# A change to a kernel

A Trainium2 kernel in raw Bass. Each change is traced through the code before it is run; then its result is given, and at the end why.

## The inputs

The reference program's inputs, by name, type and shape:

~~~text
L0_attn_x: float32 [8, 256, 128]
L0_attn_W_q: float32 [128, 128]
L0_attn_W_k: float32 [128, 128]
L0_attn_W_v: float32 [128, 128]
L0_attn_W_o: float32 [128, 128]
L0_ffn_gate_w: float32 [8, 128]
L0_ffn_shared_gate: float32 [256, 128]
L0_ffn_shared_up: float32 [256, 128]
L0_ffn_shared_down: float32 [128, 256]
L0_ffn_r_gate: float32 [8, 256, 128]
L0_ffn_r_up: float32 [8, 256, 128]
L0_ffn_r_down: float32 [8, 128, 256]
~~~

## The kernel

This version passes the check below. Parts that the changes do not touch are left out, as marked.

~~~python
from contextlib import ExitStack
import concourse.bass as bass
from concourse import mybir
from concourse.alu_op_type import AluOpType as ALU
import numpy as np
ACT = mybir.ActivationFunctionType
AX = mybir.AxisListType
F32 = mybir.dt.float32
BF16 = mybir.dt.bfloat16
I32 = mybir.dt.int32
U32 = mybir.dt.uint32
P = 128
D = 128
B, L = 8, 256
H, DH = 16, 8
F = 256
E = 8
N = B * L
TILES = N // P
CHUNK = 4
CHUNKS = TILES // CHUNK
SLOT_TILES = TILES + E - 1
LOAD = 4
LOADS = -(-SLOT_TILES // LOAD)
EPS = 1e-5
KROWS = 64
MCOL = 6 * DH
QUADS = H // 4
def build(nc, x_in, wqkv_in, wo_in, wgate_in, shgu_in, shdn_in, rgu_in, rdn_in, tab_in, tabb_in, out):
    ctx = ExitStack()
    with ctx:
        def sb(name, shape, dt):
            return ctx.enter_context(nc.sbuf_tensor(name, shape, dt))
        def sem(name):
            return ctx.enter_context(nc.semaphore(name))
        def sems(name, n):
            return [sem(f"{name}{i}") for i in range(n)]
        x = sb("x", [P, TILES, D], F32)
# ... lines 39 to 44 left out
        rdn = sb("rdn", [P, E * 2 * D], F32)
        tab = sb("tab", [P, TAB_COLS], F32)
        tabb = sb("tabb", [P, TABB_COLS], BF16)
        ident = tab[:, 0:P]
        cos = tab[:, P:P + 512].rearrange("p (t n) -> p t n", t=2)
        sin = tab[:, P + 512:P + 1024].rearrange("p (t n) -> p t n", t=2)
        o = P + 1024
        steps128 = tab[:, o:o + 16]
        before = tab[:, o + 16:o + 80].rearrange("p (e f) -> p e f", e=E)
        eminus8 = tab[:, o + 80:o + 88]
        tile_no = tab[:, o + 88:o + 88 + SLOT_TILES]
        identb = tabb[:, 0:P]
        upper = tabb[:, P:2 * P]
        onesb = tabb[:, 2 * P:3 * P]
        stats = sb("stats", [P, TILES, 6], F32)
        meanvar = sb("meanvar", [P, TILES, 2], F32)
        rstd = sb("rstd", [P, TILES], F32)
        neghalf = sb("neghalf", [P, TILES], F32)
        xn = sb("xn", [P, TILES, D], F32)
        xnT = sb("xnT", [D, N], F32)
        lgT = sb("lgT", [P, 512], F32)
# ... lines 66 to 72 left out
        score = sb("score", [P, TILES], F32)
# ... lines 74 to 77 left out
        estart = sb("estart", [P, E], F32)
        estart128 = sb("estart128", [P, E], F32)
        eend = sb("eend", [P, E], F32)
        slot8 = sb("slot8", [P, TILES, E], F32)
        slotf = sb("slotf", [P, TILES], F32)
        slot = sb("slot", [P, TILES], U32)
        ended = sb("ended", [1, SLOT_TILES, E], F32)
        expertf = sb("expertf", [1, SLOT_TILES], F32)
        expert = sb("expert", [1, SLOT_TILES], I32)
        xs = sb("xs", [P, TILES, D], F32)
        sgate = sb("sgate", [P, 2, 512], F32)
        sh = sb("sh", [P, 2, 2, 512], F32)
        xg = sb("xg", [P, LOADS * LOAD, D], F32)
        xgs = sb("xgs", [P, 2, D], F32)
        xgT = sb("xgT", [P, 2, P], F32)
        rsg = sb("rsg", [P, 2, F], F32)
        rh = sb("rh", [P, 2, F], F32)
        rhT = sb("rhT", [P, 2, 2, P], F32)
        ys = sb("ys", [P, SLOT_TILES, D], F32)
        yg = xs
        xs_dram = nc.dram_tensor("xs_sorted", (SLOT_TILES * P, D), F32, kind="Internal").ap()
        ys_dram = nc.dram_tensor("ys_sorted", (SLOT_TILES * P, D), F32, kind="Internal").ap()
        stats2 = sb("stats2", [P, 2, 6], F32)
        meanvar2 = sb("meanvar2", [P, 2, 2, 2], F32)
        rstd2 = sb("rstd2", [P, 2, 2], F32)
        xn2 = sb("xn2", [P, 2, 2, D], F32)
        xnT2 = sb("xnT2", [D, 2, L], F32)
        rc = sb("rc", [P, 2, 2 * D], F32)
        rs = sb("rs", [P, 2, 2 * D], F32)
        rot = sb("rot", [P, 2, 2 * D], F32)
        rem = sb("rem", [P, 2, 2 * D], F32)
# ... lines 109 to 115 left out
        probs = sb("probs", [P, 8, 2 * L], F32)
        pvs = sb("pvs", [P, 2, L], F32)
        rden = sb("rden", [P, 16, 2], F32)
        oatt = sb("oatt", [P, 2, D], F32)
        oT = sb("oT", [D, L], F32)
        bank = [ctx.enter_context(nc.psum_tensor(f"bank{i}", [P, 512], F32)) for i in range(8)]
        work, sbank, stbank, pvbank = bank[0:2], bank[2:4], bank[4:7], bank[7]
        x_loaded = sems("x_loaded", CHUNKS)
        tab_loaded, shw_loaded, rw_loaded, aw_loaded = (sem(n) for n in ("tab_loaded", "shw_loaded", "rw_loaded", "aw_loaded"))
        consts_set, zeros_set, zeros_stored = sem("consts_set"), sem("zeros_set"), sem("zeros_stored")
        ln_stats, ln_rstd, xn_ready = sem("ln_stats"), sem("ln_rstd"), sem("xn_ready")
        xT_filled, xT_copied = sem("xT_filled"), sem("xT_copied")
        lgT_filled, lgT_copied, lg_filled, lg_copied = (sem(n) for n in ("lgT_filled", "lgT_copied", "lg_filled", "lg_copied"))
        top_ready, tanh_ready, score_ready, onehot_ready = (sem(n) for n in ("top_ready", "tanh_ready", "score_ready", "onehot_ready"))
        rank_filled, slot_ready, xs_ready, scattered = (sem(n) for n in ("rank_filled", "slot_ready", "xs_ready", "scattered"))
        expert_ready = sem("expert_ready")
        sg_filled, su_filled, ssilu, sh_ready, sy_filled, sy_added = (sem(n) for n in ("sg_filled", "su_filled", "ssilu", "sh_ready", "sy_filled", "sy_added"))
        xg_loaded = sems("xg_loaded", LOADS)
        xgs_ready = sem("xgs_ready")
        gT_filled, gT_copied, gu_filled, rsilu, rh_ready = (sem(n) for n in ("gT_filled", "gT_copied", "gu_filled", "rsilu", "rh_ready"))
        hT_filled, hT_copied, ry_filled, ys_ready, ys_stored = (sem(n) for n in ("hT_filled", "hT_copied", "ry_filled", "ys_ready", "ys_stored"))
        gathered = sems("gathered", TILES)
        ffn_added, out_stored = sem("ffn_added"), sem("out_stored")
        waited = sem("waited")
        dve_step, pool_step = sem("dve_step"), sem("pool_step")
        uses = ["back", "qa", "ka", "mb", "oT", "wo", "xT", "qb", "kb", "ma"]
        lag = dict(back=-1, qa=1, ka=1, mb=0, oT=-1, wo=-1, xT=3, qb=1, kb=1, ma=1)
        filled = {n: sem("filled_" + n) for n in uses + ["qkv0", "qkv1"]}
        emptied = {n: sem("emptied_" + n) for n in uses + ["qkv0", "qkv1"]}
        a_stats, a_rstd, a_xn = sem("a_stats"), sem("a_rstd"), sem("a_xn")
        roped, rotated, part1, rem_ready, part2, part3, vx_ready = (sem(n) for n in ("roped", "rotated", "part1", "rem_ready", "part2", "part3", "vx_ready"))
        s_filled, s_reduced, m_split = sem("s_filled"), sem("s_reduced"), sem("m_split")
        st_filled, exp_done, pv_done, pv_copied = sem("st_filled"), sem("exp_done"), sem("pv_done"), sem("pv_copied")
        o_ready = sem("o_ready")
        def wait_apart(eng, s, value):
            eng.wait_ge(s, value)
            if not isinstance(value, int):
                eng.sem_inc(waited, 1)
        class Steps:
            def __init__(self, eng, s):
                self.eng, self.s, self.n, self.moved = eng, s, 0, 0
            def link(self, ins):
                ins.then_inc(self.s, 1)
                self.n += 1
                wait_apart(self.eng, self.s, self.n + self.moved)
            def loop(self, i, start, step, body, per, turns):
                first = self.n
                self.moved = (i - start) * (per // step)
                body()
                assert self.n == first + per, self.n - first
                self.n, self.moved = first + per * turns, 0
        PAR = 2
        FIRST_LOOPED, END_LOOPED = 2, B - 3 - (B - 3 - 2) % PAR
        class Turn:
            def __init__(self, i, u, looped):
                self.i, self.u, self.v, self.looped = i, u, 1 - u, looped
                has = lambda k: looped or 0 <= i + k < B
                self.e, self.m, self.pr, self.nx, self.f = (has(k) for k in (0, 1, 2, 3, -1))
            def from_(self, first):
                return self.looped or self.i >= first
        HH = H // 2
        def st_bank(u, h):
            return (h + u) % 3
        def st_before(u, h):
            return next(d for d in range(1, H) if st_bank(u if d <= h else 1 - u, (h - d) % H) == st_bank(u, h))
        def attention(eng, turn, steps=None, per=0):
            for i in range(-3, FIRST_LOOPED):
                turn(Turn(i, i % PAR, False))
            with eng.Fori(FIRST_LOOPED // PAR, END_LOOPED // PAR) as w:
                i = w * PAR
                def body():
                    for k in range(PAR):
                        turn(Turn(i + k, k, True))
                if steps is None:
                    body()
                else:
                    steps.loop(i, FIRST_LOOPED, PAR, body, per, (END_LOOPED - FIRST_LOOPED) // PAR)
            for i in range(END_LOOPED, B + 1):
                turn(Turn(i, i % PAR, False))
        GROUP = 4
        RLOOP = (3, SLOT_TILES - 4 - (SLOT_TILES - 7) % GROUP, GROUP)
        def routed(eng, turn, load=None):
            def group(j0, turns, has):
                experts = load(j0, turns) if load else None
                for k in range(turns):
                    turn(j0 + k, (RLOOP[0] + k) % 2, has(k), *([experts, k] if load else []))
            there = lambda j0: lambda k: lambda d: 0 <= j0 + k + d < SLOT_TILES
            group(-1, RLOOP[0] + 1, there(-1))
            with eng.Fori(*RLOOP) as j:
                group(j, GROUP, lambda k: lambda d: True)
            group(RLOOP[1], SLOT_TILES + 1 - RLOOP[1], there(RLOOP[1]))
        block = ctx.enter_context(nc.Block())
        @block.sync
        def _(sp):
            xv = x_in.rearrange("(c i p) d -> c p i d", p=P, i=CHUNK)
            sp.dma_start(x[:, 0:CHUNK, :], xv[0]).then_inc(x_loaded[0], 16)
            sp.dma_start(tab[:], tab_in).then_inc(tab_loaded, 16)
            sp.dma_start(tabb[:], tabb_in).then_inc(tab_loaded, 16)
            for c in range(1, CHUNKS):
                sp.dma_start(x[:, c * CHUNK:(c + 1) * CHUNK, :], xv[c]).then_inc(x_loaded[c], 16)
            sp.dma_start(wgate[:], wgate_in).then_inc(shw_loaded, 16)
            sp.dma_start(shgu[:], shgu_in).then_inc(shw_loaded, 16)
            sp.dma_start(shdn[:], shdn_in).then_inc(shw_loaded, 16)
            sp.wait_ge(zeros_set, 1)
            sp.dma_start(xs_dram.rearrange("(j p) d -> p j d", p=P), xg[:, 0:SLOT_TILES, :]).then_inc(zeros_stored, 16)
            sp.dma_start(rgu[:], rgu_in).then_inc(rw_loaded, 16)
            sp.dma_start(rdn[:], rdn_in).then_inc(rw_loaded, 16)
            sp.dma_start(wqkv[:], wqkv_in).then_inc(aw_loaded, 16)
            sp.dma_start(wo[:], wo_in).then_inc(aw_loaded, 16)
            for n in range(2):
                sp.wait_ge(scattered, 16 * TILES * (n + 1))
                for k in range(LOADS):
                    j0, j1 = k * LOAD, min((k + 1) * LOAD, SLOT_TILES)
                    sp.dma_start(xg[:, j0:j1, :], xs_dram[j0 * P:j1 * P, :].rearrange("(j p) d -> p j d", p=P)).then_inc(xg_loaded[k], 16)
                with sp.Fori(0, SLOT_TILES) as j:
                    sp.wait_ge(ys_ready, j + (n * SLOT_TILES + 1))
                    sp.dma_start(ys_dram[bass.ts(j, P), :], ys[:, bass.ds(j, 1), :].rearrange("p a d -> p (a d)")).then_inc(ys_stored, 16)
            ov = out.rearrange("(c i p) d -> c p i d", p=P, i=CHUNK)
            for c in range(CHUNKS):
                sp.wait_ge(ffn_added, TILES + (c + 1) * CHUNK)
                sp.dma_start(ov[c], x[:, c * CHUNK:(c + 1) * CHUNK, :]).then_inc(out_stored, 16)
            sp.wait_ge(out_stored, 16 * CHUNKS)
        @block.gpsimd
        def _(pool):
            g = nc.gpsimd
            st = Steps(pool, pool_step)
            g.memset(neghalf[:], -0.5).then_inc(consts_set, 1)
            pool.wait_ge(consts_set, 1)
            def ffn_rstd(n):
                for c in range(CHUNKS):
                    pool.wait_ge(ln_stats, n * CHUNKS + c + 1)
                    s = slice(c * CHUNK, (c + 1) * CHUNK)
                    st.link(g.tensor_scalar_add(rstd[:, s], meanvar[:, s, 1], EPS))
                    g.tensor_tensor(rstd[:, s], rstd[:, s], neghalf[:, s], ALU.pow).then_inc(ln_rstd, 1)
                    if n == 0 and c == 1:
                        g.memset(xg[:], 0.0).then_inc(zeros_set, 1)
            def scatter(n):
                pool.wait_ge(slot_ready, n + 1)
                if n == 0:
                    pool.wait_ge(zeros_stored, 16)
                for i in range(TILES):
                    pool.wait_ge(xs_ready, n * TILES + i + 1)
                    g.indirect_dma_start(
                        xs_dram, bass.IndirectOffsetOnAxis(ap=slot[:, i:i + 1], axis=0), xs[:, i, :], None,
                        bounds_check=SLOT_TILES * P - 1, oob_is_err=False).then_inc(scattered, 16)
            def stage(n):
                r = n * SLOT_TILES
                for k in range(LOADS):
                    pool.wait_ge(xg_loaded[k], 16 * (n + 1))
                def one(j, u):
                    if not isinstance(j, int) or j >= 2 or n:
                        wait_apart(pool, gT_filled, j + (r - 1))
                    g.tensor_copy(xgs[:, u, :], xg[:, bass.ds(j, 1), :].rearrange("p a d -> p (a d)")).then_inc(xgs_ready, 1)
                one(0, 0)
                one(1, 1)
                with pool.Fori(2, SLOT_TILES - SLOT_TILES % 2, 2) as j:
                    one(j, 0)
                    one(j + 1, 1)
                if SLOT_TILES % 2:
                    one(SLOT_TILES - 1, 0)
            def gather(n):
                pool.wait_ge(ys_stored, 16 * SLOT_TILES * (n + 1))
                for i in range(TILES):
                    g.indirect_dma_start(
                        yg[:, i, :], None, ys_dram, bass.IndirectOffsetOnAxis(ap=slot[:, i:i + 1], axis=0),
                        bounds_check=SLOT_TILES * P - 1, oob_is_err=False).then_inc(gathered[i], 16)
            ffn_rstd(0)
            for u in range(2):
                g.memset(kT[u][:].bitcast(F32), 0.0).then_inc(consts_set, 1)
                g.memset(vx[u][:], 0.0).then_inc(consts_set, 1)
                g.memset(parts[u][:].bitcast(F32), 0.0).then_inc(consts_set, 1)
            pool.wait_ge(consts_set, 7)
            for u in range(2):
                v5 = vx[u][:].rearrange("p t (f s g) c -> p (t f) s g c", f=2, s=2)
                for s_ in range(2):
                    g.memset(v5[:, :, s_, :, 16 + s_:17 + s_], 1.0).then_inc(consts_set, 1)
                g.memset(parts[u][:, :, 1, :, MCOL:MCOL + 3], 1.0).then_inc(consts_set, 1)
            scatter(0)
            stage(0)
            gather(0)
            def turn(T):
                i, u, v = T.i, T.u, T.v
                def split_max(half):
                    w, h0, unit = (u, HH, 2 * i + 1) if half == 0 else (v, 0, 2 * i + 2)
                    wait_apart(pool, s_reduced, 8 * unit + 8)
                    m = negmax[:, w, :, h0:h0 + HH]
                    mc = [parts[w][:, :, 0, h0:h0 + HH, MCOL + k] for k in range(3)]
                    st.link(g.tensor_copy(mc[0], m))
                    st.link(g.tensor_tensor(mrem[:], m, mc[0], ALU.subtract))
                    st.link(g.tensor_copy(mc[1], mrem[:]))
                    g.tensor_tensor(mc[2], mrem[:], mc[1], ALU.subtract).then_inc(m_split, 1)
                def rotate(t):
                    if t == 0:
                        if T.from_(0):
                            wait_apart(pool, filled["mb"], i + 1)
                        g.memset(parts[u][:, :, 0, :, MCOL:MCOL + 3], 0.0)
                    wait_apart(pool, roped, 2 * (i + 2) + t + 1)
                    g.tensor_tensor(rot[:, t, :], rc[:, t, :], rs[:, t, :], ALU.add).then_inc(rotated, 1)
                def remainder(t):
                    wait_apart(pool, part1, 2 * (i + 2) + t + 1)
                    r3 = lambda a: a[:, t, :].rearrange("p (q h d) -> p (q h) d", q=2, h=H)
                    flat = parts[u][:, t].rearrange("p q h c -> p (q h) c")
                    g.tensor_tensor(r3(rem), r3(rot), flat[:, :, 2 * DH:3 * DH], ALU.subtract).then_inc(rem_ready, 1)
                def third(t):
                    wait_apart(pool, part2, 2 * (i + 2) + t + 1)
                    for q, at in ((0, 3), (1, 0)):
                        ins = g.tensor_tensor(
                            parts[u][:, t, q, :, at * DH:(at + 1) * DH], rem[:, t, q * D:(q + 1) * D].rearrange("p (h d) -> p h d", h=H),
                            parts[u][:, t, q, :, 5 * DH:6 * DH], ALU.subtract)
                    ins.then_inc(part3, 1)
                def values(t):
                    vs = vstage[:, v, t, :].rearrange("p (f s g d) -> p f s g d", f=2, s=2, g=4)
                    vd = vx[v][:, t].rearrange("p (f s g) c -> p f s g c", f=2, s=2)
                    for k in range(2):
                        ins = g.tensor_copy(vd[:, :, k, :, k * DH:(k + 1) * DH], vs[:, :, k])
                    if t == 1:
                        ins.then_inc(vx_ready, 1)
                if T.m:
                    wait_apart(pool, emptied["qkv1"], i + 2)
                    if T.from_(1):
                        wait_apart(pool, pv_done, 4 * i)
                    values(0)
                    values(1)
                if T.e:
                    split_max(0)
                if T.pr:
                    rotate(0)
                    rotate(1)
                if T.nx:
                    wait_apart(pool, a_stats, i + 4)
                    st.link(g.tensor_scalar_add(rstd2[:, v, :], meanvar2[:, v, :, 1], EPS))
                    g.tensor_tensor(rstd2[:, v, :], rstd2[:, v, :], neghalf[:, 0:2], ALU.pow).then_inc(a_rstd, 1)
                if T.pr:
                    remainder(0)
                    remainder(1)
                    third(0)
                if T.m:
                    split_max(1)
                if T.pr:
                    third(1)
            attention(pool, turn, st, 2 * (1 + 6))
            ffn_rstd(1)
            scatter(1)
            stage(1)
            gather(1)
        @block.scalar
        def _(act):
            a = nc.scalar
            def ffn(n):
                for c in range(CHUNKS):
                    act.wait_ge(xT_filled, n * CHUNKS + c + 1)
                    a.copy(xnT[:, c * 512:(c + 1) * 512], bank[c % 2][:]).then_inc(xT_copied, 1)
                def silu(c):
                    act.wait_ge(sg_filled, n * CHUNKS + c + 1)
                    if n * CHUNKS + c:
                        act.wait_ge(sh_ready, n * CHUNKS + c)
                    for k in range(2):
                        ins = a.activation(sgate[:, k, :], bank[2 + k][:], ACT.Silu)
                        ins.then_inc(ssilu, 1)
                silu(0)
                act.wait_ge(top_ready, n + 1)
                a.activation(tanh_half[:], top[:], ACT.Tanh, scale=0.5).then_inc(tanh_ready, 1)
                act.wait_ge(score_ready, n + 1)
                for i in range(TILES):
                    a.activation(xs[:, i, :], xn[:, i, :], ACT.Copy, scale=score[:, i:i + 1]).then_inc(xs_ready, 1)
                for c in range(1, CHUNKS):
                    silu(c)
                r = n * SLOT_TILES
                def copy_gT(j, u):
                    act.wait_ge(gT_filled, j + (r + 1))
                    a.copy(xgT[:, u, :], bank[u][:, 0:P]).then_inc(gT_copied, 1)
                def turn(j, u, has):
                    if has(1):
                        act.wait_ge(gu_filled, j + (r + 2))
                        if not isinstance(j, int) or j >= 1:
                            act.wait_ge(rh_ready, j + r)
                        a.activation(rsg[:, 1 - u, :], bank[3 - u][:, 0:F], ACT.Silu).then_inc(rsilu, 1)
                    if has(3):
                        copy_gT(j + 3, 1 - u)
                    if has(0):
                        act.wait_ge(hT_filled, j + (r + 1))
                        if not isinstance(j, int) or j >= 2 or n:
                            act.wait_ge(ry_filled, j + (r - 1))
                        a.copy(rhT[:, u, :, :].rearrange("p k s -> p (k s)"), bank[4 + u][:, 0:2 * P]).then_inc(hT_copied, 1)
                copy_gT(0, 0)
                copy_gT(1, 1)
                routed(act, turn)
            def turn(T):
                i, u, v = T.i, T.u, T.v
                def exponentials(h):
                    act.wait_ge(st_filled, 16 * i + h + 1)
                    if T.from_(1) or h >= 8:
                        act.wait_ge(pv_done, 4 * i + (h // 4 - 1))
                    a.activation(probs[:, h % 8, :], stbank[st_bank(u, h)][:], ACT.Exp, scale=float(DH) ** -0.5).then_inc(exp_done, 1)
                def copy_keys(half):
                    name = ("ka", "kb")[half]
                    act.wait_ge(filled[name], i + 2)
                    src = work[uses.index(name) % 2][:].bitcast(BF16).rearrange("p (r s) -> p r s", r=4)
                    for k in range(2):
                        ins = a.copy(kT[v][64 * k:64 * k + 64, 4 * half:4 * half + 4, k, :], src[64 * k:64 * k + 64])
                    ins.then_inc(emptied[name], 1)
                def part(t, rows, src, into, ready, done):
                    act.wait_ge(ready, 2 * (i + 2) + t + 1)
                    if ready is rotated and T.from_(0):
                        act.wait_ge(filled["mb"], i + 1)
                    for q in range(2):
                        part_of = src[:, t, q * D:(q + 1) * D].rearrange("p (h d) -> p h d", h=H)
                        dst = parts[u][:, t, q, :, 0:MCOL].rearrange("p h (s d) -> p h s d", s=6)[:, :, into[q], :]
                        ins = a.copy(dst, part_of.unsqueeze(2).to_broadcast([P, H, rows, DH]))
                    ins.then_inc(done, 1)
                first = lambda t: part(t, 3, rot, (slice(0, 6, 2), slice(1, 4)), rotated, part1)
                second = lambda t: part(t, 2, rem, (slice(1, 6, 4), slice(4, 6)), rem_ready, part2)
                for half in range(2):
                    for s_ in range(HH):
                        if T.e:
                            exponentials(HH * half + s_)
                        if (half, s_) == (0, 1) and T.f:
                            act.wait_ge(pv_done, 4 * i)
                            a.copy(pvs[:].rearrange("p f s -> p (f s)"), pvbank[:]).then_inc(pv_copied, 1)
                        if (half, s_) == (1, 2) and T.f:
                            act.wait_ge(filled["oT"], i)
                            a.copy(oT[:], work[0][:, 0:L]).then_inc(emptied["oT"], 1)
                        if (half, s_) == (1, 7) and T.nx:
                            act.wait_ge(filled["xT"], i + 4)
                            a.copy(xnT2[:, v, :], work[0][:, 0:L]).then_inc(emptied["xT"], 1)
                        if half and T.pr:
                            if s_ < 2:
                                first(s_)
                            if s_ in (3, 4):
                                second(s_ - 3)
                    if T.m:
                        copy_keys(half)
# ... lines 448 to 451 left out
        def _(dve):
            v_ = nc.vector
            st = Steps(dve, dve_step)
            def normalise(o_, x_, mv, r_):
                return v_.tensor_scalar(o_, x_, mv, r_, ALU.subtract, ALU.mult)
            def ffn(n):
                def ln(c):
                    dve.wait_ge(ln_rstd, n * CHUNKS + c + 1)
                    for i in range(c * CHUNK, (c + 1) * CHUNK):
                        ins = normalise(xn[:, i, :], x[:, i, :], meanvar[:, i, 0:1], rstd[:, i:i + 1])
                        ins.then_inc(xn_ready, 1)
                for c in range(CHUNKS):
                    if n == 0:
                        dve.wait_ge(x_loaded[c], 16)
                    else:
                        dve.wait_ge(emptied["wo"], 2 * c + 2)
                    for i in range(c * CHUNK, (c + 1) * CHUNK):
                        ins = v_.bn_stats(stats[:, i, :], x[:, i, :])
                    st.link(ins)
                    for i in range(c * CHUNK, (c + 1) * CHUNK):
                        ins = v_.bn_aggr(meanvar[:, i, :], stats[:, i, :])
                    ins.then_inc(ln_stats, 1)
                    if c:
                        ln(c - 1)
                ln(CHUNKS - 1)
                dve.wait_ge(lgT_filled, n + 1)
                v_.tensor_copy(lgT[:], bank[7][:]).then_inc(lgT_copied, 1)
                dve.wait_ge(lg_filled, n + 1)
                src = bank[0][:].rearrange("p (c g k) -> p g c k", c=4, g=4)[:, :, :, 0:E]
                st.link(v_.tensor_copy(lg[:].rearrange("p (g c) e -> p g c e", g=4), src))
                lg_all = lambda a_: a_[:].unsqueeze(2).to_broadcast([P, TILES, E])
                v_.tensor_reduce(top[:], lg[:], AX.X, ALU.max).then_inc(top_ready, 1)
                dve.wait_ge(top_ready, n + 1)
                st.link(v_.tensor_tensor(is_top[:], lg[:], lg_all(top), ALU.is_equal))
                em8 = eminus8.unsqueeze(1).to_broadcast([P, TILES, E])
                st.link(v_.tensor_tensor(is_top[:], is_top[:], em8, ALU.mult))
                st.link(v_.tensor_reduce(first_top[:], is_top[:], AX.X, ALU.min))
                st.link(v_.tensor_tensor(onehot[:], em8, lg_all(first_top), ALU.is_equal))
                v_.tensor_copy(onehotb[:], onehot[:]).then_inc(onehot_ready, 1)
                dve.wait_ge(tanh_ready, n + 1)
                v_.tensor_scalar(score[:], tanh_half[:], 0.5, 0.5, ALU.mult, ALU.add).then_inc(score_ready, 1)
                def shared_hidden(c):
                    k0 = n * CHUNKS + c
                    dve.wait_ge(ssilu, 2 * k0 + 2)
                    dve.wait_ge(su_filled, k0 + 1)
                    if k0 >= 2:
                        dve.wait_ge(sy_filled, k0 - 1)
                    st.link(v_.tensor_tensor(sh[:, c % 2, 0, :], sgate[:, 0, :], bank[4][:], ALU.mult))
                    v_.tensor_tensor(sh[:, c % 2, 1, :], sgate[:, 1, :], bank[5][:], ALU.mult).then_inc(sh_ready, 1)
                def shared_add(c):
                    dve.wait_ge(sy_filled, n * CHUNKS + c + 1)
                    s = slice(c * CHUNK, (c + 1) * CHUNK)
                    xc = x[:, s, :].rearrange("p i d -> p (i d)")
                    v_.scalar_tensor_tensor(out=xc, in0=bank[6][:], scalar=0.5, in1=xc, op0=ALU.mult, op1=ALU.add).then_inc(sy_added, 1)
                dve.wait_ge(rank_filled, n + 1)
                rank = bank[7][:, 0:(TILES + 1) * E].rearrange("p (i e) -> p i e", e=E)
                st.link(v_.tensor_copy(total[:], rank[:, TILES, :]))
# ... lines 509 to 516 left out
                st.link(v_.tensor_reduce(slotf[:], slot8[:], AX.X, ALU.add))
                v_.tensor_copy(slot[:], slotf[:]).then_inc(slot_ready, 1)
                st.link(v_.tensor_tensor(eend[:], estart[:], etiles[:], ALU.add))
                st.link(v_.tensor_tensor(ended[:], eend[0:1, :].unsqueeze(1).to_broadcast([1, SLOT_TILES, E]),
# ... lines 521 to 530 left out
                def turn(j, u, has):
                    if has(1):
                        dve.wait_ge(rsilu, j + (r + 2))
                        if not isinstance(j, int) or j >= 1 or n:
                            dve.wait_ge(hT_filled, j + r)
                        v_.tensor_tensor(rh[:, 1 - u, :], rsg[:, 1 - u, :], bank[3 - u][:, F:2 * F], ALU.mult).then_inc(rh_ready, 1)
                    if has(-1):
                        dve.wait_ge(ry_filled, j + r)
                        v_.tensor_copy(ys[:, bass.ds(j - 1, 1), :].rearrange("p a d -> p (a d)"), bank[6 + (1 - u)][:, 0:D]).then_inc(ys_ready, 1)
                routed(dve, turn)
                if n:
                    add_experts(n, 0, TILES)
            def add_experts(n, i0, i1):
                if i0 == 0:
                    dve.wait_ge(sy_added, CHUNKS * (n + 1))
                for i in range(i0, i1):
                    dve.wait_ge(gathered[i], 16 * (n + 1))
                    v_.scalar_tensor_tensor(out=x[:, i, :], in0=yg[:, i, :], scalar=0.5, in1=x[:, i, :], op0=ALU.mult, op1=ALU.add).then_inc(ffn_added, 1)
            def turn(T):
                i, u, v = T.i, T.u, T.v
                def copy_queries(name):
                    w, seq = (u, i) if name == "mb" else (v, i + 1)
                    h0 = 0 if name[1] == "a" else 4
                    dve.wait_ge(filled[name], seq + 1)
                    v_.tensor_copy(qT[w][:, h0:h0 + 4, :].rearrange("p r s -> p (r s)"),
                                   work[uses.index(name) % 2][:].bitcast(BF16)).then_inc(emptied[name], 1)
                def maxima(half, k):
                    w, h0, unit = (u, HH, 2 * i + 1) if half == 0 else (v, 0, 2 * i + 2)
                    dve.wait_ge(s_filled, 8 * unit + k + 1)
                    pair, t = k // 2, k % 2
                    v_.tensor_reduce(negmax[:, w, t, h0 + 2 * pair:h0 + 2 * pair + 2], sbank[k % 2][:].rearrange("p (a s) -> p a s", a=2),
                                     AX.X, ALU.max, negate=True).then_inc(s_reduced, 1)
                def rope(t):
                    name = f"qkv{t}"
                    dve.wait_ge(filled[name], i + 3)
                    if T.from_(-1):
                        dve.wait_ge(rotated, 2 * (i + 1) + t + 1)
                    qk = sbank[t][:, 0:2 * D]
                    pairs, turned, sn = (a_.rearrange("p (r two) -> p r two", two=2) for a_ in (qk, rs[:, t, :], sin[:, t, :]))
# ... lines 570 to 572 left out
                    if T.from_(0):
                        dve.wait_ge(vx_ready, i + 1)
                    v_.tensor_copy(vstage[:, u, t, :], sbank[t][:, 2 * D:3 * D]).then_inc(emptied[name], 1)
                def tile(t, w=1):
                    return x[:, bass.ds(t, w), :].rearrange("p a d -> p (a d)")
                if not T.looped and i < 0:
                    add_experts(0, *((0, 4), (4, 10), (10, 16))[i + 3])
                def divide():
                    dve.wait_ge(filled["back"], i)
                    bk = work[uses.index("back") % 2][:]
                    st.link(v_.reciprocal(rden[:], bk.rearrange("p (x c) -> p x c", x=16)[:, :, 16:18]))
# ... lines 584 to 590 left out
                for half in range(2):
                    for s_ in range(HH):
# ... lines 593 to 596 left out
                        if (half, s_) == (1, 2) and T.nx:
                            dve.wait_ge(a_rstd, i + 4)
                            for t in range(2):
                                ins = normalise(xn2[:, v, t, :], tile(2 * (i + 3) + t), meanvar2[:, v, t, 0:1], rstd2[:, v, t:t + 1])
                                ins.then_inc(a_xn, 1)
                        if (half, s_) == (1, 6) and T.f:
                            dve.wait_ge(filled["wo"], i)
                            v_.tensor_tensor(tile(2 * (i - 1), 2), work[1][:, 0:L], tile(2 * (i - 1), 2), ALU.add).then_inc(emptied["wo"], 1)
                    if T.m:
                        copy_queries(("qa", "qb")[half])
                    if half == 0:
# ... lines 608 to 612 left out
                        if T.nx:
                            dve.wait_ge(ffn_added, 2 * (i + 3) + 2)
                            for t in range(2):
                                ins = v_.bn_stats(stats2[:, t, :], tile(2 * (i + 3) + t))
# ... lines 617 to 626 left out
        def _(pe):
            t_ = nc.tensor
            def mm(o_, l, r, start=True, stop=True, **k):
                return t_.matmul(o_, l, r, start=start, stop=stop, **k)
            def ffn(n):
                if n == 0:
                    pe.wait_ge(tab_loaded, 32)
                else:
                    pe.wait_ge(emptied["wo"], B)
                    pe.wait_ge(exp_done, 16 * B)
                for c in range(CHUNKS):
                    pe.wait_ge(xn_ready, (n * CHUNKS + c + 1) * CHUNK)
                    if c >= 2:
                        pe.wait_ge(xT_copied, n * CHUNKS + c - 1)
# ... lines 641 to 649 left out
                def shared_gate(c):
                    k0 = n * CHUNKS + c
                    if k0:
                        pe.wait_ge(ssilu, 2 * k0)
                    for k in range(2):
                        ins = mm(bank[2 + k][:], shgu[:, k * P:(k + 1) * P], xnT[:, c * 512:(c + 1) * 512])
                    ins.then_inc(sg_filled, 1)
                def shared_up(c):
                    k0 = n * CHUNKS + c
                    if k0:
                        pe.wait_ge(sh_ready, k0)
                    for k in range(2):
                        ins = mm(bank[4 + k][:], shgu[:, F + k * P:F + (k + 1) * P], xnT[:, c * 512:(c + 1) * 512])
                    ins.then_inc(su_filled, 1)
# ... lines 664 to 697 left out
                def turn_g(j, u):
                    pe.wait_ge(xgs_ready, j + (r + 1))
                    if not isinstance(j, int) or j >= 2:
                        pe.wait_ge(gT_copied, j + (r - 1))
                    t_.transpose(bank[u][:, 0:P], xgs[:, u, :], ident).then_inc(gT_filled, 1)
                def load_experts(j0, turns):
                    low = max(j0 - 1, 0) if isinstance(j0, int) else j0 - 1
                    count = turns + 2 if not isinstance(j0, int) else min(j0 + turns + 1, SLOT_TILES) - low
                    pe.load(expert_regs[0:count], expert[0:1, bass.ds(low, count)])
                    values = [t_.snap(r_, min_val=0, max_val=E - 1) for r_ in expert_regs[0:count]]
                    return values, (low - j0 if isinstance(j0, int) else -1)
                def turn(j, u, has, experts, k_):
                    values, first_ = experts
                    if has(1):
                        ex = values[k_ + 1 - first_]
                        pe.wait_ge(gT_copied, j + (r + 2))
                        if not isinstance(j, int) or j >= 1 or n:
                            pe.wait_ge(rh_ready, j + r)
                        mm(bank[3 - u][:], xgT[:, 1 - u, :], rgu[:, bass.ds(ex * (2 * F), 2 * F)]).then_inc(gu_filled, 1)
                    if has(3):
                        turn_g(j + 3, 1 - u)
                    if has(0):
                        pe.wait_ge(rh_ready, j + (r + 1))
                        for k in range(2):
                            ins = t_.transpose(bank[4 + u][:, k * P:(k + 1) * P], rh[:, u, k * P:(k + 1) * P], ident)
                        ins.then_inc(hT_filled, 1)
                    if has(-1):
                        v = 1 - u
                        ex = values[k_ - 1 - first_]
                        pe.wait_ge(hT_copied, j + r)
                        if not isinstance(j, int) or j >= 3:
                            pe.wait_ge(ys_ready, j + (r - 2))
                        for k in range(2):
                            ins = mm(bank[6 + v][:, 0:D], rhT[:, v, k, :], rdn[:, bass.ds(ex * (2 * D) + k * D, D)], start=(k == 0), stop=(k == 1))
                        ins.then_inc(ry_filled, 1)
                turn_g(0, 0)
                turn_g(1, 1)
                routed(pe, turn, load_experts)
            def turn(T):
                i, u, v = T.i, T.u, T.v
                def work_bank(name):
                    at = uses.index(name)
                    for back in range(2, 3 * len(uses), 2):
                        before_ = uses[(at - back) % len(uses)]
                        seq = i - (back - at + len(uses) - 1) // len(uses) + lag[before_]
                        if T.looped or 0 <= seq < B:
                            pe.wait_ge(emptied[before_], seq + 1)
                            break
                    return work[at % 2]
# ... lines 747 to 768 left out
                def scores_t(h):
                    if h % HH == 0:
                        pe.wait_ge(emptied[("ma", "mb")[h // HH]], i + 1)
                    back = st_before(u, h)
                    if T.from_(1) or h >= back:
                        pe.wait_ge(exp_done, 16 * i + (h - back + 1))
                    for k in range(2):
                        ins = mm(stbank[st_bank(u, h)][:, k * L:(k + 1) * L], kT[u][:, h // 2, h % 2, k * P:(k + 1) * P], qT[u][:, h // 2, :])
                    ins.then_inc(st_filled, 1)
# ... lines 778 to 791 left out
                def project(t):
                    if t == 0:
                        pe.wait_ge(emptied["xT"], i + 3)
                    if T.e:
                        pe.wait_ge(s_reduced, 16 * (i + 1))
                    mm(sbank[t][:, 0:3 * D], xnT2[:, u, t * P:(t + 1) * P], wqkv[:]).then_inc(filled[f"qkv{t}"], 1)
                for half in range(2):
# ... lines 799 to 837 left out
                    if T.e:
                        values(2 * half + 1, 0)
                        values(2 * half + 1, 1)
                    if half == 0 and T.pr:
                        project(0)
                        project(1)
            expert_regs = [pe.alloc_register(f"expert{k}") for k in range(GROUP + 2)]
            ffn(0)
            pe.wait_ge(aw_loaded, 32)
            for s_ in (gT_copied, rh_ready, hT_copied, ys_ready):
                pe.wait_ge(s_, SLOT_TILES)
            attention(pe, turn)
            ffn(1)
TAB_COLS = P + 1024 + 88 + SLOT_TILES
TABB_COLS = 3 * P
def tables():
    f = np.float32
    freqs = np.exp((-np.log(10000.0)).astype(f) * np.arange(0, DH, 2, dtype=f) / f(DH)).astype(f)
    angle = (np.arange(L, dtype=f)[:, None] * freqs).astype(f)
    cos = np.tile(np.repeat(np.cos(angle), 2, axis=1), (1, 2 * H)).reshape(2, P, 2 * D).transpose(1, 0, 2).reshape(P, 4 * D)
    signed = np.stack([-np.sin(angle), np.sin(angle)], axis=-1).reshape(L, DH)
    sin = np.tile(signed, (1, 2 * H)).reshape(2, P, 2 * D).transpose(1, 0, 2).reshape(P, 4 * D)
    row = lambda a: np.tile(np.asarray(a, f).reshape(1, -1), (P, 1))
    tab = np.concatenate([np.eye(P, dtype=f), cos, sin, row(np.arange(16) * P), row(np.tril(np.ones((E, E)), -1)),
                          row(np.arange(E) - E), row(np.arange(SLOT_TILES))], axis=1)
    tabb = np.concatenate([np.eye(P), np.triu(np.ones((P, P)), 1), np.ones((P, P))], axis=1)
    return np.ascontiguousarray(tab, f), tabb
def kernel(L0_attn_x, L0_attn_W_q, L0_attn_W_k, L0_attn_W_v, L0_attn_W_o, L0_ffn_gate_w, L0_ffn_shared_gate,
           L0_ffn_shared_up, L0_ffn_shared_down, L0_ffn_r_gate, L0_ffn_r_up, L0_ffn_r_down):
    import ml_dtypes
    import concourse.bacc as bacc
    from concourse.bass_utils import run_bass_kernel_spmd as run
    tab, tabb = tables()
    gate = np.zeros((D, 32), np.float32)
    gate[:, 0:E] = np.transpose(L0_ffn_gate_w)
    cols = lambda *a: np.concatenate([np.transpose(w) for w in a], axis=1)
    two = np.concatenate([np.transpose(L0_ffn_r_gate, (2, 0, 1)), np.transpose(L0_ffn_r_up, (2, 0, 1))], axis=2)
    arrays = {
        "x": np.reshape(L0_attn_x, (N, D)),
        "wqkv": cols(L0_attn_W_q, L0_attn_W_k, L0_attn_W_v),
        "wo": np.transpose(L0_attn_W_o),
        "wgate": gate,
        "shgu": cols(L0_ffn_shared_gate, L0_ffn_shared_up),
        "shdn": np.transpose(np.reshape(np.transpose(L0_ffn_shared_down), (2, P, D)), (1, 0, 2)),
        "rgu": np.reshape(two, (D, E * 2 * F)),
        "rdn": np.reshape(np.transpose(np.reshape(L0_ffn_r_down, (E, D, 2, P)), (3, 0, 2, 1)), (P, E * 2 * D)),
        "tab": tab,
        "tabb": tabb.astype(ml_dtypes.bfloat16),
    }
    arrays = {k: np.ascontiguousarray(v) for k, v in arrays.items()}
    nc = bacc.Bacc("TRN2", target_bir_lowering=False, num_devices=1)
    aps = [nc.dram_tensor("in_" + k, v.shape, mybir.dt.from_np(v.dtype), kind="ExternalInput").ap() for k, v in arrays.items()]
    out = nc.dram_tensor("out_x", (N, D), F32, kind="ExternalOutput").ap()
    build(nc, *aps, out)
    r = run(nc, [{"in_" + k: v for k, v in arrays.items()}], core_ids=[0])
    return np.reshape(r.results[0]["out_x"], (B, L, D))
~~~

## The check

Each version is built for the chip and then run in the instruction-level simulator with its race detector on. The run must end, and the outputs must be finite and agree with the reference within bounds. A version can fail by a data race, a semaphore race, a deadlock, NaN or inf, wrong values, a read of memory that it has not written, or a refusal by the build. The simulator fills memory that was never written with NaN and refuses most reads of bytes that still belong to an earlier tile.

## Change 1, to the kernel above

~~~diff
--- before.py
+++ after.py
@@ -22,6 +22,7 @@
 SLOT_TILES = TILES + E - 1
 LOAD = 4
 LOADS = -(-SLOT_TILES // LOAD)
+ROW = D + 1
 EPS = 1e-5
 KROWS = 64
 MCOL = 6 * DH
@@ -53,6 +54,8 @@
         before = tab[:, o + 16:o + 80].rearrange("p (e f) -> p e f", e=E)
         eminus8 = tab[:, o + 80:o + 88]
         tile_no = tab[:, o + 88:o + 88 + SLOT_TILES]
+        token_no = tab[:, o + 88 + SLOT_TILES:o + 88 + SLOT_TILES + TILES]
+        spare_no = tab[:, o + 88 + SLOT_TILES + TILES:TAB_COLS]
         identb = tabb[:, 0:P]
         upper = tabb[:, P:2 * P]
         onesb = tabb[:, 2 * P:3 * P]
@@ -84,19 +87,21 @@
         ended = sb("ended", [1, SLOT_TILES, E], F32)
         expertf = sb("expertf", [1, SLOT_TILES], F32)
         expert = sb("expert", [1, SLOT_TILES], I32)
-        xs = sb("xs", [P, TILES, D], F32)
+        xs = sb("xs", [P, TILES, ROW], F32)
         sgate = sb("sgate", [P, 2, 512], F32)
         sh = sb("sh", [P, 2, 2, 512], F32)
-        xg = sb("xg", [P, LOADS * LOAD, D], F32)
+        xg = sb("xg", [P, SLOT_TILES, ROW], F32)
+        spare = sb("spare", [P, SLOT_TILES], I32)
         xgs = sb("xgs", [P, 2, D], F32)
         xgT = sb("xgT", [P, 2, P], F32)
         rsg = sb("rsg", [P, 2, F], F32)
         rh = sb("rh", [P, 2, F], F32)
         rhT = sb("rhT", [P, 2, 2, P], F32)
         ys = sb("ys", [P, SLOT_TILES, D], F32)
-        yg = xs
-        xs_dram = nc.dram_tensor("xs_sorted", (SLOT_TILES * P, D), F32, kind="Internal").ap()
-        ys_dram = nc.dram_tensor("ys_sorted", (SLOT_TILES * P, D), F32, kind="Internal").ap()
+        yg = xs[:, :, 0:D]
+        xs_dram = nc.dram_tensor("xs_sorted", (SLOT_TILES * P, ROW), F32, kind="Internal").ap()
+        xs_slots = xs_dram.rearrange("(j p) d -> p j d", p=P)
+        y_dram = nc.dram_tensor("y_by_token", (N + SLOT_TILES * P, D), F32, kind="Internal").ap()
         stats2 = sb("stats2", [P, 2, 6], F32)
         meanvar2 = sb("meanvar2", [P, 2, 2, 2], F32)
         rstd2 = sb("rstd2", [P, 2, 2], F32)
@@ -122,7 +127,8 @@
         work, sbank, stbank, pvbank = bank[0:2], bank[2:4], bank[4:7], bank[7]
         x_loaded = sems("x_loaded", CHUNKS)
         tab_loaded, shw_loaded, rw_loaded, aw_loaded = (sem(n) for n in ("tab_loaded", "shw_loaded", "rw_loaded", "aw_loaded"))
-        consts_set, zeros_set, zeros_stored = sem("consts_set"), sem("zeros_set"), sem("zeros_stored")
+        consts_set, zeros_set, slots_cleared = sem("consts_set"), sem("zeros_set"), sem("slots_cleared")
+        numbers_set = sem("numbers_set")
         ln_stats, ln_rstd, xn_ready = sem("ln_stats"), sem("ln_rstd"), sem("xn_ready")
         xT_filled, xT_copied = sem("xT_filled"), sem("xT_copied")
         lgT_filled, lgT_copied, lg_filled, lg_copied = (sem(n) for n in ("lgT_filled", "lgT_copied", "lg_filled", "lg_copied"))
@@ -133,8 +139,8 @@
         xg_loaded = sems("xg_loaded", LOADS)
         xgs_ready = sem("xgs_ready")
         gT_filled, gT_copied, gu_filled, rsilu, rh_ready = (sem(n) for n in ("gT_filled", "gT_copied", "gu_filled", "rsilu", "rh_ready"))
-        hT_filled, hT_copied, ry_filled, ys_ready, ys_stored = (sem(n) for n in ("hT_filled", "hT_copied", "ry_filled", "ys_ready", "ys_stored"))
-        gathered = sems("gathered", TILES)
+        hT_filled, hT_copied, ry_filled, ys_ready = (sem(n) for n in ("hT_filled", "hT_copied", "ry_filled", "ys_ready"))
+        y_scattered, y_loaded = sem("y_scattered"), sems("y_loaded", CHUNKS)
         ffn_added, out_stored = sem("ffn_added"), sem("out_stored")
         waited = sem("waited")
         dve_step, pool_step = sem("dve_step"), sem("pool_step")
@@ -217,7 +223,8 @@
             sp.dma_start(shgu[:], shgu_in).then_inc(shw_loaded, 16)
             sp.dma_start(shdn[:], shdn_in).then_inc(shw_loaded, 16)
             sp.wait_ge(zeros_set, 1)
-            sp.dma_start(xs_dram.rearrange("(j p) d -> p j d", p=P), xg[:, 0:SLOT_TILES, :]).then_inc(zeros_stored, 16)
+            sp.wait_ge(numbers_set, 1)
+            sp.dma_start(xs_slots, xg[:]).then_inc(slots_cleared, 16)
             sp.dma_start(rgu[:], rgu_in).then_inc(rw_loaded, 16)
             sp.dma_start(rdn[:], rdn_in).then_inc(rw_loaded, 16)
             sp.dma_start(wqkv[:], wqkv_in).then_inc(aw_loaded, 16)
@@ -226,10 +233,15 @@
                 sp.wait_ge(scattered, 16 * TILES * (n + 1))
                 for k in range(LOADS):
                     j0, j1 = k * LOAD, min((k + 1) * LOAD, SLOT_TILES)
-                    sp.dma_start(xg[:, j0:j1, :], xs_dram[j0 * P:j1 * P, :].rearrange("(j p) d -> p j d", p=P)).then_inc(xg_loaded[k], 16)
-                with sp.Fori(0, SLOT_TILES) as j:
-                    sp.wait_ge(ys_ready, j + (n * SLOT_TILES + 1))
-                    sp.dma_start(ys_dram[bass.ts(j, P), :], ys[:, bass.ds(j, 1), :].rearrange("p a d -> p (a d)")).then_inc(ys_stored, 16)
+                    sp.dma_start(xg[:, j0:j1, :], xs_slots[:, j0:j1, :]).then_inc(xg_loaded[k], 16)
+                if n == 0:
+                    for k in range(LOADS):
+                        sp.wait_ge(xg_loaded[k], 16)
+                    sp.dma_start(xs_slots[:, :, D:ROW].bitcast(I32), spare[:].unsqueeze(2), allow_slow_non_contiguous=True).then_inc(slots_cleared, 16)
+                sp.wait_ge(y_scattered, 16 * SLOT_TILES * (n + 1))
+                yv = y_dram[0:N, :].rearrange("(c i p) d -> c p i d", p=P, i=CHUNK)
+                for c in range(CHUNKS):
+                    sp.dma_start(yg[:, c * CHUNK:(c + 1) * CHUNK, :], yv[c]).then_inc(y_loaded[c], 16)
             ov = out.rearrange("(c i p) d -> c p i d", p=P, i=CHUNK)
             for c in range(CHUNKS):
                 sp.wait_ge(ffn_added, TILES + (c + 1) * CHUNK)
@@ -251,34 +263,27 @@
                         g.memset(xg[:], 0.0).then_inc(zeros_set, 1)
             def scatter(n):
                 pool.wait_ge(slot_ready, n + 1)
-                if n == 0:
-                    pool.wait_ge(zeros_stored, 16)
+                pool.wait_ge(slots_cleared, 16 * (n + 1))
                 for i in range(TILES):
                     pool.wait_ge(xs_ready, n * TILES + i + 1)
                     g.indirect_dma_start(
                         xs_dram, bass.IndirectOffsetOnAxis(ap=slot[:, i:i + 1], axis=0), xs[:, i, :], None,
                         bounds_check=SLOT_TILES * P - 1, oob_is_err=False).then_inc(scattered, 16)
-            def stage(n):
+            def experts_io(n):
                 r = n * SLOT_TILES
-                for k in range(LOADS):
-                    pool.wait_ge(xg_loaded[k], 16 * (n + 1))
-                def one(j, u):
-                    if not isinstance(j, int) or j >= 2 or n:
-                        wait_apart(pool, gT_filled, j + (r - 1))
-                    g.tensor_copy(xgs[:, u, :], xg[:, bass.ds(j, 1), :].rearrange("p a d -> p (a d)")).then_inc(xgs_ready, 1)
-                one(0, 0)
-                one(1, 1)
-                with pool.Fori(2, SLOT_TILES - SLOT_TILES % 2, 2) as j:
-                    one(j, 0)
-                    one(j + 1, 1)
-                if SLOT_TILES % 2:
-                    one(SLOT_TILES - 1, 0)
-            def gather(n):
-                pool.wait_ge(ys_stored, 16 * SLOT_TILES * (n + 1))
-                for i in range(TILES):
-                    g.indirect_dma_start(
-                        yg[:, i, :], None, ys_dram, bass.IndirectOffsetOnAxis(ap=slot[:, i:i + 1], axis=0),
-                        bounds_check=SLOT_TILES * P - 1, oob_is_err=False).then_inc(gathered[i], 16)
+                for j in range(-4, SLOT_TILES):
+                    k = j + 4
+                    if k < SLOT_TILES:
+                        if k % LOAD == 0:
+                            pool.wait_ge(xg_loaded[k // LOAD], 16 * (n + 1))
+                        if k >= 2 or n:
+                            pool.wait_ge(gT_filled, r + k - 1)
+                        g.tensor_copy(xgs[:, k % 2, :], xg[:, k, 0:D]).then_inc(xgs_ready, 1)
+                    if j >= 0:
+                        pool.wait_ge(ys_ready, r + j + 1)
+                        g.indirect_dma_start(
+                            y_dram, bass.IndirectOffsetOnAxis(ap=xg[:, j, D:ROW].bitcast(U32), axis=0), ys[:, j, :], None,
+                            bounds_check=N + SLOT_TILES * P - 1, oob_is_err=False).then_inc(y_scattered, 16)
             ffn_rstd(0)
             for u in range(2):
                 g.memset(kT[u][:].bitcast(F32), 0.0).then_inc(consts_set, 1)
@@ -291,8 +296,7 @@
                     g.memset(v5[:, :, s_, :, 16 + s_:17 + s_], 1.0).then_inc(consts_set, 1)
                 g.memset(parts[u][:, :, 1, :, MCOL:MCOL + 3], 1.0).then_inc(consts_set, 1)
             scatter(0)
-            stage(0)
-            gather(0)
+            experts_io(0)
             def turn(T):
                 i, u, v = T.i, T.u, T.v
                 def split_max(half):
@@ -356,8 +360,7 @@
             attention(pool, turn, st, 2 * (1 + 6))
             ffn_rstd(1)
             scatter(1)
-            stage(1)
-            gather(1)
+            experts_io(1)
         @block.scalar
         def _(act):
             a = nc.scalar
@@ -377,7 +380,7 @@
                 a.activation(tanh_half[:], top[:], ACT.Tanh, scale=0.5).then_inc(tanh_ready, 1)
                 act.wait_ge(score_ready, n + 1)
                 for i in range(TILES):
-                    a.activation(xs[:, i, :], xn[:, i, :], ACT.Copy, scale=score[:, i:i + 1]).then_inc(xs_ready, 1)
+                    a.activation(xs[:, i, 0:D], xn[:, i, :], ACT.Copy, scale=score[:, i:i + 1]).then_inc(xs_ready, 1)
                 for c in range(1, CHUNKS):
                     silu(c)
                 r = n * SLOT_TILES
@@ -473,7 +476,14 @@
                     ins.then_inc(ln_stats, 1)
                     if c:
                         ln(c - 1)
+                    if c == 1 and n == 0:
+                        dve.wait_ge(tab_loaded, 32)
+                        v_.tensor_copy(spare[:], spare_no)
+                        v_.tensor_copy(xs[:, :, D].bitcast(I32), token_no)
                 ln(CHUNKS - 1)
+                if n == 0:
+                    dve.wait_ge(zeros_set, 1)
+                    v_.tensor_copy(xg[:, :, D].bitcast(I32), spare_no).then_inc(numbers_set, 1)
                 dve.wait_ge(lgT_filled, n + 1)
                 v_.tensor_copy(lgT[:], bank[7][:]).then_inc(lgT_copied, 1)
                 dve.wait_ge(lg_filled, n + 1)
@@ -544,7 +554,8 @@
                 if i0 == 0:
                     dve.wait_ge(sy_added, CHUNKS * (n + 1))
                 for i in range(i0, i1):
-                    dve.wait_ge(gathered[i], 16 * (n + 1))
+                    if i % CHUNK == 0 or i == i0:
+                        dve.wait_ge(y_loaded[i // CHUNK], 16 * (n + 1))
                     v_.scalar_tensor_tensor(out=x[:, i, :], in0=yg[:, i, :], scalar=0.5, in1=x[:, i, :], op0=ALU.mult, op1=ALU.add).then_inc(ffn_added, 1)
             def turn(T):
                 i, u, v = T.i, T.u, T.v
@@ -848,7 +859,7 @@
                 pe.wait_ge(s_, SLOT_TILES)
             attention(pe, turn)
             ffn(1)
-TAB_COLS = P + 1024 + 88 + SLOT_TILES
+TAB_COLS = P + 1024 + 88 + 2 * SLOT_TILES + TILES
 TABB_COLS = 3 * P
 def tables():
     f = np.float32
@@ -859,7 +870,8 @@
     sin = np.tile(signed, (1, 2 * H)).reshape(2, P, 2 * D).transpose(1, 0, 2).reshape(P, 4 * D)
     row = lambda a: np.tile(np.asarray(a, f).reshape(1, -1), (P, 1))
     tab = np.concatenate([np.eye(P, dtype=f), cos, sin, row(np.arange(16) * P), row(np.tril(np.ones((E, E)), -1)),
-                          row(np.arange(E) - E), row(np.arange(SLOT_TILES))], axis=1)
+                          row(np.arange(E) - E), row(np.arange(SLOT_TILES)),
+                          np.arange(N + SLOT_TILES * P, dtype=f).reshape(-1, P).T], axis=1)
     tabb = np.concatenate([np.eye(P), np.triu(np.ones((P, P)), 1), np.ones((P, P))], axis=1)
     return np.ascontiguousarray(tab, f), tabb
 def kernel(L0_attn_x, L0_attn_W_q, L0_attn_W_k, L0_attn_W_v, L0_attn_W_o, L0_ffn_gate_w, L0_ffn_shared_gate,
~~~

### Trace

1. Hunks in order.
 - `ROW = D + 1`; `token_no` and `spare_no` are new slices of `tab`.
 - `xs` becomes [P,16,129], `xg` becomes [P,23,129], `spare` [P,23] I32 is new, and `yg` is `xs[:, :, 0:D]`. `xs_dram` has 129-wide rows. `y_dram` (2048+2944 rows) replaces `ys_dram`.
 - Semaphores: `slots_cleared`, `numbers_set`, `y_scattered` and `y_loaded[4]` come in; `zeros_stored`, `ys_stored` and `gathered[16]` go.
 - SP: waits for numbers, stores `xg`, reloads it, rewrites the number column from `spare`, and loads `yg` by chunk.
 - Pool: `scatter` waits `slots_cleared`; `experts_io` replaces `stage` and `gather`.
 - ACT writes `xs[:, i, 0:D]`. DVE writes three number columns and waits `y_loaded`.
 - `TAB_COLS` and the table grow.

2. Table. `np.arange(N + SLOT_TILES * P).reshape(-1, P).T` is [128,39] with entry [p,t] = 128t+p. The old columns end at o+88+23. `token_no` takes 16 and `spare_no` takes 23, so the total is P+1024+88+46+16, which equals the new `TAB_COLS`. Token i*128+p matches the x view `"(c i p) d -> c p i d"`. Spare numbers run from 2048 to 4991, exact in fp32, so the fp32-to-int32 copy loses nothing.

3. Space per partition: `xs` +64 bytes, `xg` 12288 to 11868 (-420), `spare` +92, `tab` +156. The sum shrinks, and there are fewer semaphores.

4. Who writes column D of `xs` before `scatter(0)` reads all 129 columns? DVE does, at `v_.tensor_copy(xs[:, :, D].bitcast(I32), token_no)`, after `dve.wait_ge(tab_loaded, 32)`. It carries no increment. Pool waits `slot_ready` 1, raised by a much later DVE instruction; the Trainium skill's PSUM page calls VectorE's queue strict FIFO, and several linked DVE reads with their own waits lie between, so the copy is finished. ACT writes only 0:D, which is disjoint. The same holds for `spare`, whose SP reader sits behind `numbers_set` and `scattered`.

5. Who fills `xg` before the first store? Pool's memset raises `zeros_set`. DVE waits for it, writes column D and raises `numbers_set`. SP waits for both, then stores. Could DVE's wait hang? The memset is issued after `ln_stats` 2, which DVE raises in turns c=0 and c=1. DVE reaches the wait after `ln(3)`, needing `ln_rstd` 4; Pool gets there without any DVE increment beyond `ln_stats` 4. No cycle forms.

6. `slots_cleared` has two DMA increments. The first raises 16, which `scatter(0)` waits for. The second is issued only after SP sees `scattered` 256, which needs that Pool wait passed. `scatter(1)` waits 32. Hence 16 can only be met by the first DMA and 32 needs both; no mixing of in-flight completions.

7. `xs_dram` hazards. SP reads the rows into `xg`, waits each of six `xg_loaded` for 16, then rewrites the number column. `scatter(1)` writes after `slots_cleared` 32. The second `xg` load waits `scattered` 512. Old token data left in unused slots is finite, and their numbers are spares again, so stale rows cannot land on a token row.

8. Operands of the rewrite: [128,23,1] of int32 on both sides, one run of 4 bytes each. That gives 8 partitions times 23, or 184 descriptors per engine, far below the 65,535 of the Trainium skill's DMA page. Same dtype on both sides, so no cast is requested on SP; the `F32` transports of the number column are copies too.

9. `experts_io`, first trips, n=0. j=-4 stages k=0 after `xg_loaded[0]`; k=1 follows; k=2 waits `gT_filled` 1, k=3 waits 2. j=0 stages k=4 (`xg_loaded[1]`, `gT_filled` 3), then waits `ys_ready` 1. Does slot 0's output require k=5? PE's `ry` for slot 0 is in turn 1, behind `turn_g(4)`, which waits `xgs_ready` 5. That is k=4, already staged.

10. Middle trip j=10: k=14 waits `gT_filled` 13, whose last transpose is `turn_g(12)` in PE turn 9. Then `ys_ready` 11 needs PE turn 11, which includes `turn_g(14)` needing `xgs_ready` 15: k=14 is staged. ACT turn 10 copies gT(13) and turn 11 copies gT(14), both staged. DVE turn 11 waits `rsilu` 13, from `gu` 12, which precedes `ry` 10 in PE's turn 11. A lead of four suffices exactly. Last: j=18 stages k=22; j=19 to 22 only scatter. With n=1, r=23, k=0 waits 22 and k=1 waits 23, values already met or produced without further staging.

11. `xgs` reuse: for k >= 2, staging k needs r+k-1 transposes, thus through k-2, the previous user of slot k%2. The old upfront wait for all loads is replaced by one at each `k % LOAD == 0`. Slot j's index column was covered when k=j was staged.

12. Index operand `xg[:, j, D:ROW].bitcast(U32)` is [P,1], like `slot[:, i:i+1]`. Limits: the largest value is 4991, equal to the bound. Duplicate indices in one DMA lose writes, per the same DMA page. Each token occupies one slot and spares are 2048+128j+p, so all rows are distinct, across slots too; DMAs in flight write disjoint rows.

13. `y_dram` reads. SP waits `y_scattered` 368 = 16*23, then 736, full totals of everything issued. Rows 0..2047 are all written, provided the slot computation gives every token one slot; part of it is left out but unchanged.

14. Writes of pass 1 against reads of pass 0: DVE waits all four `y_loaded` at 16 before its adds. The three calls start at 0, 4 and 10; waits come at 0, 4, 8, 10 and 12, so i=10 and 11 wait chunk 2. `slot_ready` 2 comes later on DVE, so Pool's second scatters follow. `ys` rewrites by DVE in pass 1 follow the same `y_loaded`, which follows `y_scattered`.

15. `yg` over `xs`: SP loads after `scattered`, so the scatter sources are read. Column D survives for pass 1. ACT's pass-1 writes wait `score_ready` 2, after DVE's adds. `xg` reload in pass 1 follows `y_scattered` 368, so index reads are over.

16. Leaving Pool without `gather`: the old wait on `ys_stored` goes, and Pool enters attention while its last scatters run. The printed Pool attention code does not write `ys`, `xg` or `y_dram`; the left-out declarations do not show any alias. DVE gets its own ordering from `y_loaded`.

17. Weighing: no fault appeared. The riskiest new access is the index read of `xg[:, j, D:ROW]` scattering to `y_dram`, closed by `pool.wait_ge(xg_loaded[k // LOAD], 16 * (n + 1))` and by SP's `y_scattered` wait. Remaining risk lies in builder treatment of the bitcast strided slices and the 4-byte DMA. The forecast is a pass.

Verdict before the run: it passes the check (chance of passing: 85 in 100).

### Result

The version passed the check.

## Why change 1 passed

A near version deadlocked:

~~~text
DeadlockException: Deadlock detected!
simulate(): machine quiescent with 7 timeline(s) still parked — deadlock:
  Core 0: PE waits for PL, PL waits for DVE, DVE waits for ACT, ACT waits for PE.
  The program has branches, so an instruction said to be still to come may never run.
  Core 0: PE is stuck at I-3047 (EventSemaphore, just before kernel.py:712): xgs_ready (Sem142) is 3 and must be >= 4. PL I-218 (TensorCopy, kernel.py:280) would add 1, but comes 2 instructions after I-215, where PL is stuck; 42 more instructions would add to it.
[cut]
~~~

From that version to this one:

~~~diff
--- before.py
+++ after.py
@@ -272,11 +272,12 @@
             def experts_io(n):
                 r = n * SLOT_TILES
-                for j in range(-2, SLOT_TILES):
-                    if j + 2 < SLOT_TILES:
-                        if (j + 2) % LOAD == 0:
-                            pool.wait_ge(xg_loaded[(j + 2) // LOAD], 16 * (n + 1))
-                        if j >= 0 or n:
-                            pool.wait_ge(gT_filled, r + j + 1)
-                        g.tensor_copy(xgs[:, j % 2, :], xg[:, j + 2, 0:D]).then_inc(xgs_ready, 1)
+                for j in range(-4, SLOT_TILES):
+                    k = j + 4
+                    if k < SLOT_TILES:
+                        if k % LOAD == 0:
+                            pool.wait_ge(xg_loaded[k // LOAD], 16 * (n + 1))
+                        if k >= 2 or n:
+                            pool.wait_ge(gT_filled, r + k - 1)
+                        g.tensor_copy(xgs[:, k % 2, :], xg[:, k, 0:D]).then_inc(xgs_ready, 1)
                     if j >= 0:
                         pool.wait_ge(ys_ready, r + j + 1)
~~~

The change puts staging and the indexed scatter on one in-order Pool stream, so `pool.wait_ge(ys_ready, r + j + 1)` now stands between copies into `xgs`. That is the easiest place to break. Slot j's `ry` is issued in PE turn j+1, after that turn's `turn_g(j + 4)`, which waits `xgs_ready` r+j+5. So slot j+4 must be staged before Pool waits for slot j. `for j in range(-4, SLOT_TILES)` with `k = j + 4` stages exactly that.

The near version led by two. It staged slots 0, 1 and 2, then waited for `ys_ready` 1 before staging slot 3. The message agrees: `xgs_ready` is 3 and must be >= 4, which is PE at `turn_g(3)` in turn 0, ahead of slot 0's transposes to `hT_filled`. Pool is stuck at I-215, short of I-218. The printed part of the message does not show the semaphores of the other waits; likely DVE wants `rsilu` 3 in turn 1 and ACT wants `gT_filled` 4 for `copy_gT(3, ...)`. By the same count a lead of three would stop at `turn_g(4)` (not run).

The deciding rule comes from the code's program order per engine, confirmed by the message: a copy that a result depends on must precede the wait for that result.

On a chip. No chip run of this version is shown, and a pass in the simulator leaves that open.

The trace in hindsight. Steps 9 and 10 decided it: slot 0's `ry` sits behind `turn_g(4)`, at j=10 the requirement is k=14, and "A lead of four suffices exactly" is the boundary that the near version misses by two.

Step 14 is false at "DVE waits all four `y_loaded` at 16 before its adds": the first add waits `y_loaded[0]` alone, and all four are waited only by i=12. Its order for pass 1 stands.

Step 4 infers that the increment-free copies finished from queue order and later linked instructions; no printed wait names them. Step 16 leans on left-out declarations, and step 13 on a partly left-out slot computation. The pass settles the builder doubts of step 17 about the bitcast slices and the 4-byte DMA, in the simulator's check only.

To carry over. When one in-order engine both stages inputs and waits for outputs of a software pipeline, find the latest input that the consumer's program order demands before the awaited output, and check that it is staged before that wait.
